# A change to a kernel

A Trainium2 kernel in raw Bass. Each change is traced through the code before it is run; then its result is given, and at the end why.

## The inputs

The reference program's inputs, by name, type and shape:

~~~text
x: float32 [8, 112, 256]
ctx_1024: float32 [8, 375, 256]
mask_SxS2_ik0: int32 [112, 375]
L0_attn_w_qkv: float32 [256, 768]
L0_attn_b_qkv: float32 [768]
L0_attn_w_out: float32 [256, 256]
L0_attn_b_out: float32 [256]
L0_xattn_Wq: float32 [256, 256]
L0_xattn_Wk: float32 [256, 256]
L0_xattn_Wv: float32 [256, 256]
L0_ffn_W1: float32 [1024, 256]
L0_ffn_b1: float32 [1024]
L0_ffn_W2: float32 [256, 1024]
L0_ffn_b2: float32 [256]
~~~

## The kernel

This version passes the check below. Parts that the changes do not touch are left out, as marked.

~~~python
from contextlib import ExitStack
import concourse.bass as bass
from concourse import mybir
ALU = mybir.AluOpType
ACT = mybir.ActivationFunctionType
AX = mybir.AxisListType
F32 = mybir.dt.float32
F32R = mybir.dt.float32r
BF16 = mybir.dt.bfloat16
I32 = mybir.dt.int32
B, S, D = 8, 112, 256
T = B * S
P = 128
KD = D // P
NH, DH = 16, 16
S2 = 375
CC, CP = 3, 125
F = 1024
FB = F // P
TC = 512
HALVES = 2
HB = B // HALVES
HT = HB * S
NG, GH = 4, 4
QUAD = 32
WARM, WARM_GAP = 30, 6
EDGE = S - 1 - 64
MAGIC = 0x5F3759DF
STRIDE, WINDOW = 32, 64
EPS = 1e-5
BIG = -1.0e30
PARTS = 3
QK = 6 * DH
QKM = QK + 2
Q_RUNS = [(0, 0, 3), (3, 0, 2), (5, 0, 1)]
K_RUNS = [(0, 0, 3), (3, 1, 2), (5, 2, 1)]
def build(nc, x, ctx_rows, ctx_cols, mask, w_qkv, b_qk, b_v, w_out, b_out, wq, wk, wv_t,
          w1_t, b1, w2_t, b2, eye, eye_b, k_ones, band, band_t, out):
    with ExitStack() as stack:
        def sb(name, shape, dt=F32, where=stack):
            return where.enter_context(nc.sbuf_tensor(name, shape, dt))
        def bank(name):
            return stack.enter_context(nc.psum_tensor(name, [P, 512], F32))
        def sem(name):
            return stack.enter_context(nc.semaphore(name))
# ... lines 46 to 56 left out
        bout_s = sb("bout_s", [S, D])
        b1_s = sb("b1_s", [P, FB])
        b2_s = sb("b2_s", [S, D])
        eye_s = sb("eye_s", [P, P])
# ... lines 61 to 93 left out
        w1_s = sb("w1_s", [P, KD, F])
        w2_s = sb("w2_s", [P, FB, D])
        w1_r = sb("w1_r", [P, KD, F], F32R)
        w2_r = sb("w2_r", [P, FB, D], F32R)
        wsum = sb("wsum", [P, 2, 4])
        thr = sb("thr", [P, 3, 2])
        low_s = sb("low_s", [P, 2, TC])
        with ExitStack() as first:
            wqkv_s = sb("wqkv_s", [P, KD, 3 * D], F32, first)
            wh_s = sb("wh_s", [P, KD, 3 * D], F32R, first)
            part_s = sb("part_s", [P, 4, PARTS, HT], BF16, first)
            rest_s = sb("rest_s", [P, 2, HT], F32, first)
        ctx_r = sb("ctx_r", [CP, B * CC, D])
        sc_s = sb("sc_s", [S, S2])
# ... lines 108 to 116 left out
            ctx_t = sb("ctx_t", [P, KD, B * S2], F32, early)
        xh_t = sb("xh_t", [P, KD, T], F32R)
        xl_t = sb("xl_t", [P, KD, T], F32R)
        h_s = sb("h_s", [P, 4, HT])
        hh_s = sb("hh_s", [P, FB, T], F32R)
        hl_s = sb("hl_s", [P, FB, T], F32R)
        parts_d = nc.dram_tensor("parts_d", (2, PARTS, P, 2, T), BF16, kind="Internal").ap()
        banks = [bank(f"bank{i}") for i in range(8)]
        def sems(names):
            return [sem(n) for n in names.split()]
        ld_eye, ld_x0, ld_x1, ld_qk, ld_v, ld_c, ld_wx = sems("ld_eye ld_x0 ld_x1 ld_qk ld_v ld_c ld_wx")
        ld_x = [ld_x0, ld_x1]
        ld_ctxt, ld_ctxr = sems("ld_ctxt0 ld_ctxt1 ld_ctxt2 ld_ctxt3"), sems("ld_ctxr0 ld_ctxr1 ld_ctxr2 ld_ctxr3")
        ld_w = sems("ld_w1 ld_w2")
        warm_ok, ones_ok, vones_ok, kones_ok, mask_ok, ovz_ok = sems("warm_ok ones_ok vones_ok kones_ok mask_ok ovz_ok")
        st_ok, mv_ok, var_ok, root_ok, xn_ok = sems("st_ok mv_ok var_ok root_ok xn_ok")
        wh_ok, wl_ok, xnl_ok = sems("wh_ok wl_ok xnl_ok")
        xnp_ok, xnt_ok, qkp_ok, p1_ok, r1_ok, p2_ok, p3_ok, vp_ok, v_ok, xb_ok = sems(
            "xnp_ok xnt_ok qkp_ok p1_ok r1_ok p2_ok p3_ok vp_ok v_ok xb_ok")
        pw_ok = sems("pw_ok0 pw_ok1 pw_ok2 pw_ok3")
        qk_ld = sems("qk_ld0 qk_ld1")
        wa_p, wa_ok, ws_ok, wsp_ok, thr_sum, thr_mean, thr_ok, low_ok, tern_ok = sems(
            "wa_p wa_ok ws_ok wsp_ok thr_sum thr_mean thr_ok low_ok tern_ok")
        s_ok, max_ok, mt_ok, sh_ok, sl_ok, shift_ld = sems("s_ok max_ok mt_ok sh_ok sl_ok shift_ld")
        woh_ok, wol_ok, otl_ok, ytl_ok = sems("woh_ok wol_ok otl_ok ytl_ok")
        st_p, exp_ok, pv_ok, ov_ok, op_ok, rec_ok, o_ok, otp_ok, ot_ok, ao_ok, x1_ok = sems(
            "st_p exp_ok pv_ok ov_ok op_ok rec_ok o_ok otp_ok ot_ok ao_ok x1_ok")
        xr_ok, xtp_ok, xt_ok, ttp_ok, tt_ok, s2_ok, sc_ok, nm2_ok, e2_ok, r2_ok = sems(
            "xr_ok xtp_ok xt_ok ttp_ok tt_ok s2_ok sc_ok nm2_ok e2_ok r2_ok")
        ptp_ok, pt_ok, yp_ok, yt_ok, co_ok, x2_ok = sems(
            "ptp_ok pt_ok yp_ok yt_ok co_ok x2_ok")
        x3p_ok, x3h_ok, x3l_ok, hp_ok, h_ok, hh_ok, hho_ok, hl_ok, f_ok, y2_ok, xb2_ok, st_out = sems(
            "x3p_ok x3h_ok x3l_ok hp_ok h_ok hh_ok hho_ok hl_ok f_ok y2_ok xb2_ok st_out")
        warm_s = x1_s[:, 0, :].bitcast(BF16)[:, 0:HT]
        def by_vector(h, f):
            return h == 1 and f % 2 == 1
        def after(eng, signal, count):
            if count > 0:
                eng.wait_ge(signal, count)
        V0, OV, OP, SMALL, AO = 4, 4, 5, 6, 7
        XT, TT, SC, YY, PT, CO = 0, 0, 1, 2, 3, 5
        HID = (6, 7)
        OUT = (4, 0, 1, 3)
        block = stack.enter_context(nc.Block())
        @block.sync
        def _(sp):
            for h in range(HALVES):
                sp.dma_start(x_s[:, HB * h:HB * h + HB, :],
                             x[HB * h:HB * h + HB].rearrange("b s d -> s b d")).then_inc(ld_x[h], 16)
                if h == 0:
                    sp.dma_start(wqkv_s[:, :, 0:2 * D],
                                 w_qkv[:, 0:2 * D].rearrange("(k p) e -> p k e", p=P)).then_inc(ld_qk, 16)
                    sp.dma_start(bqk_s[:], b_qk).then_inc(ld_qk, 16)
            sp.dma_start(wqkv_s[:, :, 2 * D:3 * D],
                         w_qkv[:, 2 * D:3 * D].rearrange("(k p) e -> p k e", p=P)).then_inc(ld_v, 16)
            sp.dma_start(bv_s[:], b_v.partition_broadcast(S)).then_inc(ld_v, 16)
            for dst, src in ((eyeb_s, eye_b), (band_s, band), (bandt_s, band_t), (mask_i, mask),
                             (bout_s, b_out.partition_broadcast(S)), (b2_s, b2.partition_broadcast(S)), (b1_s, b1)):
                sp.dma_start(dst[:], src).then_inc(ld_c, 16)
            sp.dma_start(k_st[QK:QKM].rearrange("p h t -> p (h t)"), k_ones).then_inc(kones_ok, 16)
            for w, src in ((wq_s, wq), (wk_s, wk), (wvt_s, wv_t), (wout_s, w_out)):
                sp.dma_start(w[:], src.rearrange("(k p) e -> p k e", p=P)).then_inc(ld_wx, 16)
            def stack_parts(h, side, i):
                for m in (2 * side, 2 * side + 1):
                    sp.wait_ge(pw_ok[m], 16 * (h + 1))
                dst, runs = ((q_st, Q_RUNS), (k_st, K_RUNS))[side]
                row, part, count = runs[i]
                toks = slice(HT * h, HT * h + HT)
                if side == 0:
                    src = parts_d[0, part:part + count, :, :, toks].rearrange("c (d g) k t -> (c d) (g k) t", d=DH)
                else:
                    src = parts_d[1, part, :, :, toks].rearrange(
                        "(d g) k t -> d (g k) t", d=DH).unsqueeze(0).to_broadcast([count, DH, NH, HT])
                sp.dma_start(dst[DH * row:DH * (row + count), :, toks], src).then_inc(qk_ld[h], 16)
            def parts_to_dram(n):
                h, m = n // 4, n % 4
                sp.wait_ge(p3_ok, n + 1)
                sp.dma_start(parts_d[m // 2, :, :, m % 2, HT * h:HT * h + HT].rearrange("c p t -> p c t"),
                             part_s[:, m]).then_inc(pw_ok[m], 16)
            for n in range(4):
# ... lines 197 to 202 left out
            for b in range(B):
                sp.wait_ge(sl_ok, b + 1)
                for r in range(2):
                    sp.dma_start(q_st[QK + r:QK + r + 1, :, S * b:S * b + S],
                                 shift[:, r, :]).then_inc(shift_ld, 16)
                for side, i in (((0, 0),), ((0, 1), (0, 2), (1, 0)), ((1, 1), (1, 2)))[b] if b < 3 else ():
                    stack_parts(1, side, i)
            for b in range(B):
                sp.wait_ge(y2_ok, b + 1)
                sp.dma_start(out[b], x_s[:, b, :]).then_inc(st_out, 16)
            sp.wait_ge(st_out, 16 * B)
        @block.gpsimd
        def _(pool):
            def ternary(i):
                pool.wait_ge(thr_ok, 2)
                w, t = ((w1_s, w1_r), (w2_s, w2_r))[i]
                wf = w[:].rearrange("p a b -> p (a b)")
                tf = t[:].rearrange("p a b -> p (a b)")
                for c in range(KD * F // TC):
                    n = KD * F // TC * i + c
                    sl = slice(TC * c, TC * c + TC)
                    after(pool, tern_ok, n - 1)
                    pool.tensor_scalar(low_s[:, c % 2, :], wf[:, sl], thr[:, 2, i:i + 1], None, ALU.is_lt).then_inc(low_ok, 1)
                    pool.tensor_scalar(wf[:, sl], wf[:, sl], thr[:, 1, i:i + 1], None, ALU.is_gt).then_inc(low_ok, 1)
                    pool.wait_ge(low_ok, 2 * n + 2)
                    pool.tensor_tensor(tf[:, sl], wf[:, sl], low_s[:, c % 2, :], ALU.subtract).then_inc(tern_ok, 1)
            pool.memset(warm_s, 0.0).then_inc(warm_ok, 1)
            pool.dma_start(eye_s[:], eye).then_inc(ld_eye, 16)
            for c in range(5):
                cols = slice(P * c, P * c + P) if c < 4 else slice(2 * D, 3 * D)
                pool.wait_ge(wh_ok, c + 1)
                pool.tensor_tensor(wl_s[:, :, cols], wqkv_s[:, :, cols], wh_s[:, :, cols].bitcast(F32),
                                   ALU.subtract).then_inc(wl_ok, 1)
            for n in range(8):
                pool.wait_ge(p2_ok, n + 1)
                pool.tensor_tensor(part_s[:, n % 4, 2, :], rest_s[:, n % 2, :], part_s[:, n % 4, 1, :],
                                   ALU.subtract).then_inc(p3_ok, 1)
                if n == 0:
                    pool.memset(ones_s[:], 1.0).then_inc(ones_ok, 1)
                    pool.memset(v_s[:, :, :, DH:DH + 1], 1.0).then_inc(vones_ok, 1)
            pool.wait_ge(woh_ok, 1)
            pool.tensor_tensor(wout_l[:], wout_s[:], wout_h[:].bitcast(F32), ALU.subtract).then_inc(wol_ok, 1)
            pool.wait_ge(ld_c, 16 * 7)
            pool.wait_ge(xn_ok, B)
# ... lines 247 to 249 left out
            pool.wait_ge(xnp_ok, 2 * KD)
            pool.tensor_tensor(wvt_l[:], wvt_s[:], wvt_h[:].bitcast(F32), ALU.subtract).then_inc(wol_ok, 1)
            def ctx_cols_load(c):
                cols = slice(2 * S2 * c, 2 * S2 * (c + 1))
                pool.dma_start(ctx_t[:, :, cols], ctx_cols[:, cols].rearrange("(k p) t -> p k t", p=P)).then_inc(ld_ctxt[c], 16)
            def ctx_rows_load(c):
                rows = slice(2 * CC * c, 2 * CC * (c + 1))
                pool.dma_start(ctx_r[:, rows, :],
                               ctx_rows.rearrange("(c p) d -> p c d", p=CP)[:, rows, :]).then_inc(ld_ctxr[c], 16)
            pool.wait_ge(shift_ld, 32 * 3)
            for k in range(KD):
                pool.dma_start(w1_s[:, k, :], w1_t[P * k:P * k + P, :]).then_inc(ld_w[0], 16)
            pool.wait_ge(shift_ld, 32 * 4)
            for k in range(KD):
                pool.dma_start(w2_s[:, FB // 2 * k:FB // 2 * (k + 1), :],
                               w2_t.rearrange("(k p) d -> p k d", p=P)[:, FB // 2 * k:FB // 2 * (k + 1), :]).then_inc(ld_w[1], 16)
            pool.wait_ge(qk_ld[1], 16 * (len(Q_RUNS) + len(K_RUNS)))
            pool.wait_ge(qkp_ok, 8)
            pool.wait_ge(vp_ok, B)
            ctx_cols_load(0)
            for c in range(HB):
                pool.wait_ge(shift_ld, 32 * (c + 5))
                if c + 1 < HB:
                    ctx_cols_load(c + 1)
                ctx_rows_load(c)
            pool.wait_ge(thr_sum, 1)
            pool.tensor_scalar(thr[:, 0, :], thr[:, 0, :], 1.0 / (F * D), 1e-8, ALU.mult, ALU.max).then_inc(thr_mean, 1)
            pool.wait_ge(thr_mean, 1)
            for j, c in ((1, 0.5), (2, -0.5)):
                pool.tensor_scalar(thr[:, j, :], thr[:, 0, :], c, None, ALU.mult).then_inc(thr_ok, 1)
            ternary(0)
            ternary(1)
            for b in range(B):
                pool.wait_ge(x2_ok, b + 1)
                pool.tensor_tensor(x_s[:, b, :], x1_s[:, b, :], b2_s[:], ALU.add).then_inc(xb2_ok, 1)
        @block.scalar
        def _(act):
            def wide(n, at=0):
                return banks[n][:, at:at + KD * S].rearrange("p (k s) -> p k s", k=KD)
            def rows_out(h):
                for k in range(KD):
                    act.wait_ge(xnp_ok, KD * h + k + 1)
                    act.copy(xnh_t[:, k, HT * h:HT * h + HT], banks[k][:, 0:HT]).then_inc(xnt_ok, 1)
            def first_part(n):
                act.wait_ge(qkp_ok, n + 1)
                after(act, pw_ok[n % 4], 16 * (n // 4))
                act.activation(part_s[:, n % 4, 0, :], banks[2 + n % 2][:, 0:HT], ACT.Identity,
                               bias=bqk_s[:, n % 4:n % 4 + 1]).then_inc(p1_ok, 1)
            def second_part(n):
                act.wait_ge(r1_ok, n + 1)
                act.copy(part_s[:, n % 4, 1, :], rest_s[:, n % 2, :]).then_inc(p2_ok, 1)
            for c in range(5):
                cols = slice(P * c, P * c + P) if c < 4 else slice(2 * D, 3 * D)
                act.wait_ge(*((ld_qk, 32) if c < 4 else (ld_v, 32)))
                act.copy(wh_s[:, :, cols], wqkv_s[:, :, cols]).then_inc(wh_ok, 1)
            rows_out(0)
            first_part(0)
            for n in range(1, 4):
                first_part(n)
                second_part(n - 1)
            second_part(3)
            rows_out(1)
            first_part(4)
            for n in range(5, 8):
                first_part(n)
# ... lines 315 to 320 left out
            def shift_high(b):
                act.wait_ge(mt_ok, b + 1)
                after(act, shift_ld, 32 * b)
                act.copy(shift[:, 0, :], banks[SMALL][0:NH, 0:S]).then_inc(sh_ok, 1)
            def values_out(b):
                act.wait_ge(pv_ok, NG * b + NG)
                after(act, op_ok, b)
                act.copy(ov_s[:], banks[OV][:, 0:NG * S].rearrange("p (g s) -> p g s", g=NG)).then_inc(ov_ok, 1)
            def probs(b, g):
                n = NG * b + g
                act.wait_ge(st_p, n + 1)
                after(act, pv_ok, n - 1)
                act.activation(pt_s[:, g % 2, :, :],
                               banks[2 + g % 2][0:S, 0:GH * S].rearrange("p (h s) -> p h s", h=GH),
                               ACT.Exp, scale=DH ** -0.5).then_inc(exp_ok, 1)
            def heads_out(b):
                act.wait_ge(otp_ok, b + 1)
                after(act, ao_ok, b)
                act.copy(ot_h[:], wide(SMALL)).then_inc(ot_ok, 1)
            def a_slot(b):
                if 0 <= b - 1 < B:
                    shift_high(b - 1)
                if 0 <= b - 3 < B:
                    values_out(b - 3)
                if 0 <= b - 2 < B:
                    probs(b - 2, 0)
                    probs(b - 2, 1)
                if 0 <= b - 3 < B:
                    heads_out(b - 3)
                if b == 3:
                    act.wait_ge(wol_ok, 1)
                    act.copy(wvt_h[:], wvt_s[:]).then_inc(woh_ok, 1)
                if 0 <= b - 2 < B:
                    probs(b - 2, 2)
                    probs(b - 2, 3)
            def norm_out(b):
                act.wait_ge(xtp_ok, b + 1)
                after(act, ttp_ok, b)
                act.copy(xt_s[:], wide(XT)).then_inc(xt_ok, 1)
            def query_out(b):
                act.wait_ge(ttp_ok, b + 1)
                after(act, s2_ok, b)
                act.copy(tt_s[:], wide(TT, KD * S)).then_inc(tt_ok, 1)
            def cross_probs(b):
                act.wait_ge(nm2_ok, b + 1)
                after(act, ptp_ok, b)
                after(act, r2_ok, b)
                act.activation(p2_s[:], sc_s[:], ACT.Exp, bias=red_s[:, 0:1],
                               accum_out=red_s[:, 1:2]).then_inc(e2_ok, 1)
            def probs_out(b):
                act.wait_ge(ptp_ok, b + 1)
                after(act, yp_ok, b)
                act.copy(p2t_s[:], banks[PT][0:CP, 0:CC * S].rearrange("p (c s) -> p c s", c=CC)).then_inc(pt_ok, 1)
            def context_out(b):
                act.wait_ge(yp_ok, b + 1)
                after(act, co_ok, b)
                act.copy(yt_h[:], wide(YY)).then_inc(yt_ok, 1)
            def x_slot(b):
                if 0 <= b - 1 < B:
                    probs_out(b - 1)
                if b + 1 < B:
                    norm_out(b + 1)
                if b < B:
                    cross_probs(b)
                if 0 <= b - 1 < B:
                    context_out(b - 1)
                if b + 1 < B:
                    query_out(b + 1)
            def ffn_in(h):
                for k in range(KD):
                    act.wait_ge(x3p_ok, KD * h + k + 1)
                    act.copy(xh_t[:, k, HT * h:HT * h + HT], banks[HID[k]][:, 0:HT]).then_inc(x3h_ok, 1)
            def ffn_hidden(h, f):
                n = FB * h + f
                act.wait_ge(hp_ok, n + 1)
                after(act, hl_ok, n - 3)
                act.activation(h_s[:, n % 4, :], banks[HID[n % 2]][:, 0:HT], ACT.Gelu,
                               bias=b1_s[:, f:f + 1]).then_inc(h_ok, 1)
                if f:
                    hidden_high(h, f - 1)
                if f == FB - 1:
                    hidden_high(h, f)
            def hidden_high(h, f):
                if not by_vector(h, f):
                    n = FB * h + f
                    act.wait_ge(h_ok, n + 1)
                    act.copy(hh_s[:, f, HT * h:HT * h + HT], h_s[:, n % 4, :]).then_inc(hh_ok, 1)
            for b in range(B):
                a_slot(b)
            shift_high(B - 1)
            values_out(B - 3)
            probs(B - 2, 0)
            probs(B - 2, 1)
            norm_out(0)
            heads_out(B - 3)
            probs(B - 2, 2)
            probs(B - 2, 3)
            query_out(0)
            values_out(B - 2)
            probs(B - 1, 0)
            probs(B - 1, 1)
            norm_out(1)
            cross_probs(0)
            heads_out(B - 2)
            probs(B - 1, 2)
            query_out(1)
            probs(B - 1, 3)
            values_out(B - 1)
            probs_out(0)
            norm_out(2)
            cross_probs(1)
            heads_out(B - 1)
            context_out(0)
            query_out(2)
            for b in range(2, B - 1):
                x_slot(b)
            act.wait_ge(ld_c, 16 * 7)
            probs_out(B - 2)
            ffn_in(0)
            cross_probs(B - 1)
            context_out(B - 2)
            act.wait_ge(s2_ok, B)
            ffn_hidden(0, 0)
            probs_out(B - 1)
            ffn_hidden(0, 1)
            ffn_hidden(0, 2)
            context_out(B - 1)
            for f in range(3, FB):
                ffn_hidden(0, f)
            ffn_in(1)
            for f in range(FB):
                ffn_hidden(1, f)
        @block.vector
        def _(dve):
            def row_stats(n, b):
                dve.bn_stats(stats[:, n, b, :], (x_s if n == 0 else x1_s)[:, b, :]).then_inc(st_ok, 1)
            def root_guess(n, h):
                cols = slice(HB * h, HB * h + HB)
                call = HALVES * n + h
                dve.wait_ge(st_ok, HB * (call + 1))
                for b in range(HB * h, HB * h + HB):
                    dve.bn_aggr(mv[:, n, b, :], stats[:, n, b, :]).then_inc(mv_ok, 1)
                dve.wait_ge(mv_ok, HB * (call + 1))
                v = var[:, n, cols]
                dve.tensor_scalar(v, mv[:, n, cols, 1], EPS, None, ALU.add).then_inc(var_ok, 1)
                dve.wait_ge(var_ok, call + 1)
                dve.tensor_scalar(root[:, n, 0, cols].bitcast(I32), v.bitcast(I32), -0.5, float(MAGIC),
                                  ALU.mult, ALU.add).then_inc(root_ok, 1)
            def newton_step(n, h, i):
                cols = slice(HB * h, HB * h + HB)
                v, y, done = var[:, n, cols], root[:, n, i, cols], 10 * (HALVES * n + h) + 3 * i
                dve.wait_ge(root_ok, done + 1)
                dve.tensor_tensor(tmp[:, 0, cols], y, y, ALU.mult).then_inc(root_ok, 1)
                dve.wait_ge(root_ok, done + 2)
                dve.scalar_tensor_tensor(tmp[:, 1, cols], tmp[:, 0, cols], -0.5, v,
                                         ALU.mult, ALU.mult).then_inc(root_ok, 1)
                dve.wait_ge(root_ok, done + 3)
                dve.scalar_tensor_tensor(root[:, n, i + 1, cols], tmp[:, 1, cols], 1.5, y,
                                         ALU.add, ALU.mult).then_inc(root_ok, 1)
            def inverse_root(n, h):
                root_guess(n, h)
                for i in range(3):
                    newton_step(n, h, i)
                dve.wait_ge(root_ok, 10 * (HALVES * n + h + 1))
            def normalize(dst, n, b, signal):
                dve.tensor_scalar(dst, (x_s if n == 0 else x1_s)[:, b, :], mv[:, n, b, 0:1], root[:, n, 3, b:b + 1],
                                  ALU.subtract, ALU.mult).then_inc(signal, 1)
            def remainder(n):
                dve.wait_ge(p1_ok, n + 1)
                after(dve, p3_ok, n - 1)
                dve.scalar_tensor_tensor(rest_s[:, n % 2, :], banks[2 + n % 2][:, 0:HT], bqk_s[:, n % 4:n % 4 + 1],
                                         part_s[:, n % 4, 0, :], ALU.add, ALU.subtract).then_inc(r1_ok, 1)
            def rows_low(h):
                for k in range(KD):
                    dve.wait_ge(xnt_ok, KD * h + k + 1)
                    dve.tensor_tensor(xnl_t[:, k, HT * h:HT * h + HT], banks[k][:, 0:HT],
                                      xnh_t[:, k, HT * h:HT * h + HT].bitcast(F32), ALU.subtract).then_inc(xnl_ok, 1)
            def add_value_bias(b):
                dve.wait_ge(ld_v, 32)
                dve.wait_ge(vp_ok, b + 1)
                dve.tensor_tensor(v_s[:, b, :, 0:DH],
                                  banks[V0 + b % 4][0:S, 0:D].rearrange("p (h d) -> p h d", h=NH),
                                  bv_s[:].rearrange("p (h d) -> p h d", h=NH), ALU.add).then_inc(v_ok, 1)
            dve.wait_ge(ld_x[0], 16)
            for b in range(HB):
                row_stats(0, b)
            inverse_root(0, 0)
            for b in range(HB):
                normalize(xn_s[:, b, :], 0, b, xn_ok)
            dve.wait_ge(ld_x[1], 16)
            for b in range(HB, B):
                row_stats(0, b)
            rows_low(0)
            root_guess(0, 1)
            newton_step(0, 1, 0)
            remainder(0)
            newton_step(0, 1, 1)
            remainder(1)
            newton_step(0, 1, 2)
            dve.wait_ge(root_ok, 10 * HALVES)
            normalize(xn_s[:, 4, :], 0, 4, xn_ok)
# ... lines 522 to 531 left out
            for n in range(4, 8):
                remainder(n)
            for b in range(HB, B):
                add_value_bias(b)
            def weight_sum(i, k):
                dve.wait_ge(ld_w[i], 32)
                n = KD * F // 4
                w = (w1_s, w2_s)[i]
                dve.tensor_reduce(wsum[:, i, k:k + 1], w[:].rearrange("p a b -> p (a b)")[:, n * k:n * k + n],
                                  AX.X, ALU.add, apply_absolute_value=True).then_inc(ws_ok, 1)
            def weight_totals():
                dve.wait_ge(wsp_ok, 1)
                dve.tensor_reduce(thr[:, 0, :], banks[AO][:, 0:8].rearrange("p (i k) -> p i k", k=4),
                                  AX.X, ALU.add).then_inc(thr_sum, 1)
            def low_part(low, high, bank_n, done, n, signal):
                dve.wait_ge(done, n + 1)
                dve.tensor_tensor(low[:], banks[bank_n][:, 0:KD * S].rearrange("p (k s) -> p k s", k=KD),
                                  high[:].bitcast(F32), ALU.subtract).then_inc(signal, 1)
            def clear_values_bank():
                dve.wait_ge(v_ok, B)
                dve.memset(banks[OV][:, 0:NG * S], 0.0).then_inc(ovz_ok, 1)
            def cross_mask():
                dve.wait_ge(ld_c, 16 * 7)
                dve.tensor_scalar(mask_s, mask_i[:], 0.0, BIG, ALU.is_equal, ALU.mult).then_inc(mask_ok, 1)
            def shift_low(b):
                dve.wait_ge(sh_ok, b + 1)
                dve.tensor_tensor(shift[:, 1, :], banks[SMALL][0:NH, 0:S], shift[:, 0, :], ALU.subtract).then_inc(sl_ok, 1)
            def row_max(b, g):
                dve.wait_ge(s_ok, NG * b + g + 1)
                if g == 0:
                    after(dve, mt_ok, b)
                dve.tensor_reduce(nmax[:, GH * g:GH * g + GH],
                                  banks[g % 2][0:S, 0:GH * S].rearrange("p (h s) -> p h s", h=GH),
                                  AX.X, ALU.max, negate=True).then_inc(max_ok, 1)
            def divide(b):
                dve.wait_ge(op_ok, b + 1)
                after(dve, otp_ok, b)
                o = banks[OP][0:S, :].rearrange("p (h d) -> p h d", d=QUAD)
                dve.reciprocal(rec_s[:], o[:, :, DH]).then_inc(rec_ok, 1)
                dve.wait_ge(rec_ok, b + 1)
                dve.tensor_tensor(o_s[:].rearrange("p (h d) -> p h d", h=NH), o[:, :, 0:DH],
                                  rec_s[:].unsqueeze(2).to_broadcast([S, NH, DH]), ALU.mult).then_inc(o_ok, 1)
            def heads_low(b):
                after(dve, ao_ok, b)
                low_part(ot_l, ot_h, SMALL, ot_ok, b, otl_ok)
            def context_low(b):
                after(dve, co_ok, b)
                low_part(yt_l, yt_h, YY, yt_ok, b, ytl_ok)
            def residual(b):
                dve.wait_ge(ao_ok, b + 1)
                dve.wait_ge(xb_ok, b + 1)
                dve.tensor_tensor(x1_s[:, b, :], banks[AO][0:S, 0:D], x_s[:, b, :], ALU.add).then_inc(x1_ok, 1)
                dve.wait_ge(x1_ok, b + 1)
                row_stats(1, b)
            def a_slot(b):
                if 0 <= b - 1 < B:
                    shift_low(b - 1)
                if b == B - 1:
                    weight_sum(1, 3)
                if b < B:
                    row_max(b, 0)
                if 0 <= b - 3 < B:
                    divide(b - 3)
                if b < B:
                    for g in range(1, NG):
                        row_max(b, g)
                        if b == 1 and g == 1:
                            clear_values_bank()
                        if 0 <= 3 * (b - 4) + g - 3 < 8 - (b == B - 1):
                            weight_sum((3 * (b - 4) + g - 3) // 4, (3 * (b - 4) + g - 3) % 4)
                        if 0 <= b - 3 and g == 2:
                            heads_low(b - 3)
                        if b == B - 1:
                            if g == 1:
                                root_guess(1, 0)
                            newton_step(1, 0, g - 1)
                if 0 <= b - 3 < B:
                    residual(b - 3)
            def norm_rows(b):
                after(dve, xtp_ok, b)
                normalize(xr_s[:], 1, b, xr_ok)
            def cross_max(b):
                dve.wait_ge(s2_ok, b + 1)
                after(dve, e2_ok, b)
                dve.scalar_tensor_tensor(sc_s[:], banks[SC][0:S, 0:S2], D ** -0.5, mask_s,
                                         ALU.mult, ALU.add).then_inc(sc_ok, 1)
                dve.wait_ge(sc_ok, b + 1)
                dve.tensor_reduce(red_s[:, 0:1], sc_s[:], AX.X, ALU.max, negate=True).then_inc(nm2_ok, 1)
            def cross_reciprocal(b):
                dve.wait_ge(e2_ok, b + 1)
                after(dve, x2_ok, b - 1)
                dve.reciprocal(rec2_s[:, b % 2:b % 2 + 1], red_s[:, 1:2]).then_inc(r2_ok, 1)
            def cross_residual(b):
                dve.wait_ge(co_ok, b + 1)
                dve.wait_ge(r2_ok, b + 1)
                dve.scalar_tensor_tensor(x1_s[:, b, :], banks[CO][0:S, 0:D], rec2_s[:, b % 2:b % 2 + 1],
                                         x1_s[:, b, :], ALU.mult, ALU.add).then_inc(x2_ok, 1)
                dve.wait_ge(x2_ok, b + 1)
                row_stats(2, b)
            def ffn_norm(b):
                dve.wait_ge(root_ok, 10 * (2 * HALVES + b // HB + 1))
                normalize(xn_s[:, b, :], 2, b, xn_ok)
            def ffn_in(h):
                for k in range(KD):
                    dve.wait_ge(x3h_ok, KD * h + k + 1)
                    dve.tensor_tensor(xl_t[:, k, HT * h:HT * h + HT], banks[HID[k]][:, 0:HT],
                                      xh_t[:, k, HT * h:HT * h + HT].bitcast(F32), ALU.subtract).then_inc(x3l_ok, 1)
            def ffn_hidden(h, f):
                n = FB * h + f
                toks = slice(HT * h, HT * h + HT)
                if by_vector(h, f):
                    dve.wait_ge(h_ok, n + 1)
                    dve.tensor_copy(hh_s[:, f, toks], h_s[:, n % 4, :]).then_inc(hho_ok, 1)
                    dve.wait_ge(hho_ok, f // 2 + 1)
                else:
                    dve.wait_ge(hh_ok, f + 1 if h == 0 else FB + f // 2 + 1)
                dve.tensor_tensor(hl_s[:, f, toks], h_s[:, n % 4, :], hh_s[:, f, toks].bitcast(F32),
                                  ALU.subtract).then_inc(hl_ok, 1)
            def ffn_out(b):
                dve.wait_ge(f_ok, b + 1)
                dve.wait_ge(xb2_ok, b + 1)
                dve.tensor_tensor(x_s[:, b, :], banks[OUT[b % 4]][0:S, 0:D], x_s[:, b, :], ALU.add).then_inc(y2_ok, 1)
            for b in range(B):
                a_slot(b)
            dve.wait_ge(root_ok, 10 * (HALVES + 1))
            norm_rows(0)
            shift_low(B - 1)
            divide(B - 3)
            cross_mask()
            weight_totals()
            norm_rows(1)
            heads_low(B - 3)
            residual(B - 3)
            divide(B - 2)
            cross_max(0)
            cross_reciprocal(0)
            norm_rows(2)
            heads_low(B - 2)
            residual(B - 2)
            divide(B - 1)
            cross_max(1)
            norm_rows(3)
            heads_low(B - 1)
            cross_reciprocal(1)
            context_low(0)
            residual(B - 1)
            cross_residual(0)
            root_guess(1, 1)
            cross_max(2)
            newton_step(1, 1, 0)
            cross_reciprocal(2)
            newton_step(1, 1, 1)
            context_low(1)
            newton_step(1, 1, 2)
            dve.wait_ge(root_ok, 10 * 2 * HALVES)
            norm_rows(4)
            cross_residual(1)
            for b in (3, 4):
                cross_max(b)
                norm_rows(b + 2)
                cross_reciprocal(b)
                context_low(b - 1)
                cross_residual(b - 1)
            cross_max(5)
            root_guess(2, 0)
            norm_rows(7)
            cross_reciprocal(5)
            newton_step(2, 0, 0)
            context_low(4)
            newton_step(2, 0, 1)
            cross_residual(4)
            dve.wait_ge(xnp_ok, 4)
            cross_max(6)
            newton_step(2, 0, 2)
            ffn_norm(0)
            cross_reciprocal(6)
            ffn_norm(1)
            context_low(5)
            ffn_norm(2)
            cross_residual(5)
            ffn_norm(3)
            cross_max(7)
            ffn_in(0)
            cross_reciprocal(7)
            context_low(6)
            cross_residual(6)
            for f in range(2):
                ffn_hidden(0, f)
            context_low(7)
            cross_residual(7)
            root_guess(2, 1)
            for f in range(2, 5):
                ffn_hidden(0, f)
                newton_step(2, 1, f - 2)
            for f in range(5, FB):
                ffn_hidden(0, f)
                ffn_norm(f - 1)
            ffn_norm(7)
            ffn_in(1)
            for f in range(FB):
                if f == 2:
                    ffn_out(2)
                if f == 0:
                    ffn_out(0)
                    ffn_out(1)
                ffn_hidden(1, f)
            for b in range(HB - 1, B):
                ffn_out(b)
        @block.tensor
        def _(pe):
            def rows_to_columns(h, first, signal, to=(0, 1)):
                for k in range(KD):
                    for i in range(HB):
                        pe.wait_ge(xn_ok, first + HB * h + i + 1)
                        if first == 0:
                            after(pe, xnl_ok, KD * h)
                        mm = pe.transpose(banks[to[k]][:, S * i:S * i + S],
                                          xn_s[:, HB * h + i, P * k:P * k + P], eye_s[0:S, 0:S])
                    mm.then_inc(signal, 1)
            def split_over_k(out, lhs, rhs):
                for k in range(KD):
                    mm = pe.matmul(out, lhs(k), rhs(k), start=(k == 0), stop=(k == KD - 1))
                return mm
            def exact_product(out, left, right, late, late_low=None):
                products = ((0, 0), (1, 0), (0, 1)) if late == "right" else ((0, 0), (0, 1), (1, 0))
                for i, (a, b) in enumerate(products):
                    if i == 2 and late_low:
                        pe.wait_ge(*late_low)
                    for k in range(KD):
                        mm = pe.matmul(out, left[a](k), right[b](k), start=(i == 0 and k == 0),
                                       stop=(i == 2 and k == KD - 1))
                return mm
            def both(high, low, a, b):
                return [lambda k: high[:, k, a:b], lambda k: low[:, k, a:b]]
            def query_key_block(n):
                h, m = n // 4, n % 4
                after(pe, r1_ok, n - 1)
                pe.wait_ge(wh_ok, m + 1)
                pe.wait_ge(wl_ok, m + 1)
                exact_product(banks[2 + n % 2][:, 0:HT], both(wh_s, wl_s, P * m, P * m + P),
                              both(xnh_t, xnl_t, HT * h, HT * h + HT), "right",
                              (xnl_ok, KD * (h + 1))).then_inc(qkp_ok, 1)
            def value_rows(b):
                after(pe, v_ok, b - 3)
                pe.wait_ge(wh_ok, 5)
                pe.wait_ge(wl_ok, 5)
                exact_product(banks[V0 + b % 4][0:S, 0:D], both(xnh_t, xnl_t, S * b, S * b + S),
                              both(wh_s, wl_s, 2 * D, 3 * D), "left",
                              (xnl_ok, KD * (b // HB + 1))).then_inc(vp_ok, 1)
            def keep_warm(count):
                for _ in range(count):
                    pe.matmul(banks[AO][:, 0:HT], warm_s[:, 0:P], warm_s, start=True, stop=True)
            pe.wait_ge(warm_ok, 1)
            keep_warm(WARM)
# ... lines 786 to 796 left out
            for n in range(4, 8):
                query_key_block(n)
            for b in range(HB, B):
                value_rows(b)
            def query_key_weights(m):
                split_over_k(banks[m][:, 0:D], lambda k: wq_s[:, k, P * m:P * m + P],
                             lambda k: wk_s[:, k, :]).then_inc(wa_p, 1)
# ... lines 804 to 809 left out
            def masked_scores(bank, mask, left, right, toks, g, deep, signal):
                s = banks[bank][0:S, 0:GH * S]
                for i in range(GH):
                    pe.matmul(s[:, S * i:S * i + S], left[0:deep, GH * g + i, toks], right[0:deep, GH * g + i, toks],
                              start=(i == 0), stop=False)
                heads = s.rearrange("p (h s) -> p h s", h=GH)
                for a in (0, S - EDGE):
                    mm = pe.matmul(heads[:, :, a:a + EDGE], eyeb_s[0:S, 0:S],
                                   mask[:, a:a + EDGE].unsqueeze(1).to_broadcast([S, GH, EDGE]), start=False, stop=(a > 0))
                mm.then_inc(signal, 1)
            def scores(b, g):
                after(pe, max_ok, NG * b + g - 1)
                masked_scores(g % 2, band_s, q_st, k_st, slice(S * b, S * b + S), g, QK, s_ok)
            def scores_t(b, g):
                if g == 0:
                    pe.wait_ge(shift_ld, 32 * (b + 1))
                after(pe, exp_ok, NG * b + g - 1)
                masked_scores(2 + g % 2, bandt_s, k_st, q_st, slice(S * b, S * b + S), g, QKM, st_p)
            def values(b, g):
                pe.wait_ge(exp_ok, NG * b + g + 1)
                if g == 0:
                    after(pe, ov_ok, b)
                for i in range(GH):
                    mm = pe.matmul(banks[OV][QUAD * i:QUAD * i + DH + 1, S * g:S * g + S], v_s[:, b, GH * g + i, :],
                                   pt_s[:, g % 2, i, :], start=True, stop=True)
                mm.then_inc(pv_ok, 1)
            def values_to_rows(b):
                pe.wait_ge(ov_ok, b + 1)
                after(pe, o_ok, b)
                for g in range(NG):
                    mm = pe.transpose(banks[OP][0:S, P * g:P * g + P], ov_s[:, g, :], eye_s[:])
                mm.then_inc(op_ok, 1)
            def heads_to_columns(b):
                pe.wait_ge(o_ok, b + 1)
                pe.wait_ge(sl_ok, min(B, b + 3))
                for k in range(KD):
                    mm = pe.transpose(banks[SMALL][:, S * k:S * k + S], o_s[:, P * k:P * k + P], eye_s[0:S, 0:S])
                mm.then_inc(otp_ok, 1)
            def max_to_columns(b):
                pe.wait_ge(max_ok, NG * b + NG)
                after(pe, sl_ok, b)
                after(pe, otl_ok, b - 2)
                pe.transpose(banks[SMALL][0:NH, 0:S], nmax[:], eye_s[0:S, 0:S]).then_inc(mt_ok, 1)
            def project(b):
                pe.wait_ge(ot_ok, b + 1)
                after(pe, x1_ok, b)
                pe.wait_ge(wol_ok, 1)
                exact_product(banks[AO][0:S, 0:D], both(ot_h, ot_l, 0, S), both(wout_h, wout_l, 0, D), "left",
                              (otl_ok, b + 1)).then_inc(ao_ok, 1)
            def weight_sums():
                pe.wait_ge(ws_ok, 8)
                pe.wait_ge(ones_ok, 1)
                pe.wait_ge(x1_ok, 5)
                pe.matmul(banks[AO][:, 0:8], ones_s[:], wsum[:].rearrange("p a b -> p (a b)"),
                          start=True, stop=True).then_inc(wsp_ok, 1)
            def a_slot(b):
                for g in range(NG):
                    if b < B:
                        scores(b, g)
                    if b < 2:
                        keep_warm(1)
                    if 0 <= b - 2 < B:
                        scores_t(b - 2, g)
                        if g:
                            if b == 2 and g == 1:
                                pe.wait_ge(ovz_ok, 1)
                                pe.wait_ge(vones_ok, 1)
                            values(b - 2, g - 1)
                    if 0 <= b - 3 < B:
                        if g == 0:
                            values_to_rows(b - 3)
                        if g == 1:
                            heads_to_columns(b - 3)
                        if g == 3:
                            project(b - 3)
                if 0 <= b - 2 < B:
                    values(b - 2, NG - 1)
                if b < B:
                    max_to_columns(b)
            def norm_to_columns(b):
                pe.wait_ge(xr_ok, b + 1)
                after(pe, tt_ok, b)
                for k in range(KD):
                    mm = pe.transpose(banks[XT][:, S * k:S * k + S], xr_s[:, P * k:P * k + P], eye_s[0:S, 0:S])
                mm.then_inc(xtp_ok, 1)
            def queries(b):
                pe.wait_ge(xt_ok, b + 1)
                for m in range(KD):
                    mm = split_over_k(banks[TT][:, S * (KD + m):S * (KD + m + 1)], lambda k: wa_s[:, k, P * m:P * m + P],
                                      lambda k: xt_s[:, k, :])
                mm.then_inc(ttp_ok, 1)
            def cross_scores(b):
                pe.wait_ge(tt_ok, b + 1)
                pe.wait_ge(ld_ctxt[b // 2], 16)
                after(pe, sc_ok, b)
                split_over_k(banks[SC][0:S, 0:S2], lambda k: tt_s[:, k, :],
                             lambda k: ctx_t[:, k, S2 * b:S2 * b + S2]).then_inc(s2_ok, 1)
            def probs_to_columns(b):
                pe.wait_ge(e2_ok, b + 1)
                after(pe, pt_ok, b)
                for c in range(CC):
                    mm = pe.transpose(banks[PT][0:CP, S * c:S * c + S], p2_s[:, CP * c:CP * c + CP], eye_s[0:S, 0:S])
                mm.then_inc(ptp_ok, 1)
            def weighted_context(b):
                pe.wait_ge(pt_ok, b + 1)
                pe.wait_ge(ld_ctxr[b // 2], 16)
                after(pe, ytl_ok, b)
                for m in range(KD):
                    for c in range(CC):
                        mm = pe.matmul(banks[YY][:, S * m:S * m + S], ctx_r[:, b * CC + c, P * m:P * m + P],
                                       p2t_s[:, c, :], start=(c == 0), stop=(c == CC - 1))
                mm.then_inc(yp_ok, 1)
            def cross_project(b):
                pe.wait_ge(yt_ok, b + 1)
                after(pe, x2_ok, b)
                pe.wait_ge(wol_ok, 2)
                exact_product(banks[CO][0:S, 0:D], both(yt_h, yt_l, 0, S), both(wvt_h, wvt_l, 0, D), "left",
                              (ytl_ok, b + 1)).then_inc(co_ok, 1)
            def x_slot(b):
                if 0 <= b - 1 < B:
                    probs_to_columns(b - 1)
                if b < B:
                    cross_scores(b)
                if b + 1 < B:
                    norm_to_columns(b + 1)
                if 0 <= b - 1 < B:
                    weighted_context(b - 1)
                if b + 1 < B:
                    queries(b + 1)
                if 0 <= b - 1 < B:
                    cross_project(b - 1)
            def ffn_in(h):
                after(pe, h_ok, FB * h)
                rows_to_columns(h, B, x3p_ok, HID)
            def ffn_hidden(h, f):
                n = FB * h + f
                if f == 0:
                    pe.wait_ge(x3l_ok, KD * h + KD)
                after(pe, h_ok, n - 1)
                for k in range(KD):
                    for j, part in enumerate((xh_t, xl_t)):
                        mm = pe.matmul(banks[HID[n % 2]][:, 0:HT], w1_r[:, k, P * f:P * f + P],
                                       part[:, k, HT * h:HT * h + HT], start=(k == 0 and j == 0),
                                       stop=(k == KD - 1 and j == 1))
                mm.then_inc(hp_ok, 1)
            def ffn_out(b):
                after(pe, y2_ok, b - 3)
                for f in range(FB):
                    pe.wait_ge(hl_ok, FB * (b // HB) + f + 1)
                    for j, part in enumerate((hh_s, hl_s)):
                        mm = pe.matmul(banks[OUT[b % 4]][0:S, 0:D], part[:, f, S * b:S * b + S], w2_r[:, f, :],
                                       start=(f == 0 and j == 0), stop=(f == FB - 1 and j == 1))
                mm.then_inc(f_ok, 1)
            pe.wait_ge(ld_c, 16 * 7)
            pe.wait_ge(kones_ok, 16)
            pe.wait_ge(wa_ok, KD)
            pe.wait_ge(r1_ok, 8)
            for b in range(B):
                if b % HB == 0:
                    pe.wait_ge(qk_ld[b // HB], 16 * (len(Q_RUNS) + len(K_RUNS)))
                a_slot(b)
            scores_t(B - 2, 0)
            values_to_rows(B - 3)
            weight_sums()
            scores_t(B - 2, 1)
            values(B - 2, 0)
            norm_to_columns(0)
            heads_to_columns(B - 3)
            scores_t(B - 2, 2)
            values(B - 2, 1)
            scores_t(B - 2, 3)
            values(B - 2, 2)
            pe.wait_ge(thr_sum, 1)
            project(B - 3)
            queries(0)
            values(B - 2, 3)
            scores_t(B - 1, 0)
            values_to_rows(B - 2)
            cross_scores(0)
            scores_t(B - 1, 1)
# ... lines 990 to 1016 left out
            pe.wait_ge(tern_ok, KD * F // TC)
            ffn_hidden(0, 0)
            cross_project(B - 2)
            ffn_hidden(0, 1)
            probs_to_columns(B - 1)
            ffn_hidden(0, 2)
            weighted_context(B - 1)
            ffn_hidden(0, 3)
            cross_project(B - 1)
            for f in range(4, FB):
                ffn_hidden(0, f)
            pe.wait_ge(tern_ok, 2 * KD * F // TC)
            pe.wait_ge(tt_ok, B)
# ... lines 1030 to 1033 left out
            ffn_out(1)
            ffn_hidden(1, 0)
            ffn_hidden(1, 1)
            ffn_out(2)
            for f in range(2, FB):
                ffn_hidden(1, f)
            for b in range(HB - 1, B):
                ffn_out(b)
def kernel(**inputs):
# ... lines 1043 to 1045 left out
    def rows(a):
        return np.ascontiguousarray(a)
# ... lines 1048 to 1056 left out
    arrays = {
# ... lines 1058 to 1069 left out
        "w1_t": rows(np.asarray(inputs["L0_ffn_W1"]).T),
        "b1": rows(np.asarray(inputs["L0_ffn_b1"]).reshape(FB, P).T),
        "w2_t": rows(np.asarray(inputs["L0_ffn_W2"]).T),
        "b2": rows(inputs["L0_ffn_b2"]),
# ... lines 1074 to 1080 left out
    aps = {name: nc.dram_tensor(name, a.shape, mybir.dt.from_np(a.dtype), kind="ExternalInput").ap()
           for name, a in arrays.items()}
    out = nc.dram_tensor("out", (B, S, D), F32, kind="ExternalOutput").ap()
# ... lines 1084 to 1086 left out
~~~

## The check

Each version is built for the chip and then run in the instruction-level simulator with its race detector on. The run must end, and the outputs must be finite and agree with the reference within bounds. A version can fail by a data race, a semaphore race, a deadlock, NaN or inf, wrong values, a read of memory that it has not written, or a refusal by the build. The simulator fills memory that was never written with NaN and refuses most reads of bytes that still belong to an earlier tile. The race detector takes semaphore waits and drains, with what follows from them, as order. Queue order serves between TensorE's matmuls and transposes, except in the row-tile case below; on another engine it does not order a compute instruction's write after an earlier compute instruction's read, whatever the distance. It also counts as data races, when nothing orders them, two engines on one PSUM bank and 32-partition quadrant, reads included; two matmuls from different row tiles of one tiling mode into one bank and quadrant; and two Pool instructions in which different Q7 cores both read or both write the same 16 partitions, the cores being counted from each operand's start partition. A wait on an engine's compute instruction covers its earlier compute instructions. Most reads of SBUF or PSUM bytes last written under another tensor's name are refused, padding included.

## Change 1, to the kernel above

~~~diff
--- before.py
+++ after.py
@@ -145,17 +145,24 @@
             "xr_ok xtp_ok xt_ok ttp_ok tt_ok s2_ok sc_ok nm2_ok e2_ok r2_ok")
         ptp_ok, pt_ok, yp_ok, yt_ok, co_ok, x2_ok = sems(
             "ptp_ok pt_ok yp_ok yt_ok co_ok x2_ok")
-        x3p_ok, x3h_ok, x3l_ok, hp_ok, h_ok, hh_ok, hho_ok, hl_ok, f_ok, y2_ok, xb2_ok, st_out = sems(
-            "x3p_ok x3h_ok x3l_ok hp_ok h_ok hh_ok hho_ok hl_ok f_ok y2_ok xb2_ok st_out")
+        x3p_ok, x3h_ok, x3l_ok, hp_ok, h_ok, hh_ok, hho_ok, hl_ok, hlp_ok, f_ok, y2_ok, xb2_ok, st_out = sems(
+            "x3p_ok x3h_ok x3l_ok hp_ok h_ok hh_ok hho_ok hl_ok hlp_ok f_ok y2_ok xb2_ok st_out")
         warm_s = x1_s[:, 0, :].bitcast(BF16)[:, 0:HT]
         def by_vector(h, f):
             return h == 1 and f % 2 == 1
+        def wait_low(eng, n):
+            if n in POOL_LOW:
+                eng.wait_ge(hlp_ok, POOL_LOW.index(n) + 1)
+            else:
+                eng.wait_ge(hl_ok, n + 1 - sum(m < n for m in POOL_LOW))
         def after(eng, signal, count):
             if count > 0:
                 eng.wait_ge(signal, count)
         V0, OV, OP, SMALL, AO = 4, 4, 5, 6, 7
         XT, TT, SC, YY, PT, CO = 0, 0, 1, 2, 3, 5
         HID = (6, 7)
+        SUM_STEPS = [(4, 2), (4, 3), (5, 1), (5, 2), (5, 3), (6, 1), (6, 2), (6, 3)]
+        POOL_LOW = (2, 4)
         OUT = (4, 0, 1, 3)
         block = stack.enter_context(nc.Block())
         @block.sync
@@ -280,6 +287,11 @@
             ternary(0)
             ternary(1)
             for b in range(B):
+                if b == B - 1:
+                    for n in POOL_LOW:
+                        pool.wait_ge(hh_ok, n + 1)
+                        pool.tensor_tensor(hl_s[:, n, 0:HT], h_s[:, n % 4, :], hh_s[:, n, 0:HT].bitcast(F32),
+                                           ALU.subtract).then_inc(hlp_ok, 1)
                 pool.wait_ge(x2_ok, b + 1)
                 pool.tensor_tensor(x_s[:, b, :], x1_s[:, b, :], b2_s[:], ALU.add).then_inc(xb2_ok, 1)
         @block.scalar
@@ -393,7 +405,8 @@
             def ffn_hidden(h, f):
                 n = FB * h + f
                 act.wait_ge(hp_ok, n + 1)
-                after(act, hl_ok, n - 3)
+                if n >= 4:
+                    wait_low(act, n - 4)
                 act.activation(h_s[:, n % 4, :], banks[HID[n % 2]][:, 0:HT], ACT.Gelu,
                                bias=b1_s[:, f:f + 1]).then_inc(h_ok, 1)
                 if f:
@@ -429,8 +442,8 @@
             probs_out(0)
             norm_out(2)
             cross_probs(1)
+            context_out(0)
             heads_out(B - 1)
-            context_out(0)
             query_out(2)
             for b in range(2, B - 1):
                 x_slot(b)
@@ -586,8 +599,6 @@
             def a_slot(b):
                 if 0 <= b - 1 < B:
                     shift_low(b - 1)
-                if b == B - 1:
-                    weight_sum(1, 3)
                 if b < B:
                     row_max(b, 0)
                 if 0 <= b - 3 < B:
@@ -597,9 +608,9 @@
                         row_max(b, g)
                         if b == 1 and g == 1:
                             clear_values_bank()
-                        if 0 <= 3 * (b - 4) + g - 3 < 8 - (b == B - 1):
-                            weight_sum((3 * (b - 4) + g - 3) // 4, (3 * (b - 4) + g - 3) % 4)
-                        if 0 <= b - 3 and g == 2:
+                        if (b, g) in SUM_STEPS:
+                            weight_sum(*divmod(SUM_STEPS.index((b, g)), 4))
+                        if b >= 3 and g == 2:
                             heads_low(b - 3)
                         if b == B - 1:
                             if g == 1:
@@ -653,9 +664,9 @@
                 dve.tensor_tensor(x_s[:, b, :], banks[OUT[b % 4]][0:S, 0:D], x_s[:, b, :], ALU.add).then_inc(y2_ok, 1)
             for b in range(B):
                 a_slot(b)
+            shift_low(B - 1)
             dve.wait_ge(root_ok, 10 * (HALVES + 1))
             norm_rows(0)
-            shift_low(B - 1)
             divide(B - 3)
             cross_mask()
             weight_totals()
@@ -676,8 +687,8 @@
             context_low(0)
             residual(B - 1)
             cross_residual(0)
+            cross_max(2)
             root_guess(1, 1)
-            cross_max(2)
             newton_step(1, 1, 0)
             cross_reciprocal(2)
             newton_step(1, 1, 1)
@@ -696,8 +707,8 @@
             root_guess(2, 0)
             norm_rows(7)
             cross_reciprocal(5)
+            context_low(4)
             newton_step(2, 0, 0)
-            context_low(4)
             newton_step(2, 0, 1)
             cross_residual(4)
             dve.wait_ge(xnp_ok, 4)
@@ -720,12 +731,16 @@
             context_low(7)
             cross_residual(7)
             root_guess(2, 1)
-            for f in range(2, 5):
-                ffn_hidden(0, f)
-                newton_step(2, 1, f - 2)
-            for f in range(5, FB):
-                ffn_hidden(0, f)
-                ffn_norm(f - 1)
+            newton_step(2, 1, 0)
+            ffn_hidden(0, 3)
+            newton_step(2, 1, 1)
+            ffn_hidden(0, 5)
+            newton_step(2, 1, 2)
+            ffn_norm(4)
+            ffn_hidden(0, 6)
+            ffn_norm(5)
+            ffn_hidden(0, 7)
+            ffn_norm(6)
             ffn_norm(7)
             ffn_in(1)
             for f in range(FB):
@@ -955,7 +970,7 @@
             def ffn_out(b):
                 after(pe, y2_ok, b - 3)
                 for f in range(FB):
-                    pe.wait_ge(hl_ok, FB * (b // HB) + f + 1)
+                    wait_low(pe, FB * (b // HB) + f)
                     for j, part in enumerate((hh_s, hl_s)):
                         mm = pe.matmul(banks[OUT[b % 4]][0:S, 0:D], part[:, f, S * b:S * b + S], w2_r[:, f, :],
                                        start=(f == 0 and j == 0), stop=(f == FB - 1 and j == 1))
~~~

### Trace

1. The diff, in order.
- Semaphores: `hlp_ok` is added.
- Helpers: `wait_low`, `SUM_STEPS` and `POOL_LOW = (2, 4)` are added.
- Pool: before its last `xb2_ok` step it computes `hl_s[:, n, 0:HT]` for n = 2, 4, reading `h_s` and `hh_s`.
- Scalar: `after(act, hl_ok, n - 3)` becomes `wait_low(act, n - 4)`, and `context_out(0)` goes before `heads_out(B - 1)`.
- Vector: weight sums are rescheduled over `w1_s`, `w2_s`, `wsum` and `ws_ok`. `shift_low(B - 1)` precedes the `root_ok` wait. `cross_max(2)` and `context_low(4)` move one place earlier. FFN half 0 omits f = 2, 4, and its Newton steps and norms are re-interleaved.
- TensorE: `ffn_out` waits by `wait_low`.

2. Counts of the split signal. Vector's `hl_ok` order is now n = 0, 1, 3, 5, 6, 7, then 8 to 15, so the values are 1, 2, 3, 4, 5, 6, 7 to 14. `wait_low` gives n=0:1, n=1:2, n=3: 4-1 = 3, n=5: 6-2 = 4, n=7: 6, n=8: 7, n=15: 14. Pool gives `hlp_ok` 1 for n=2 and 2 for n=4, and `POOL_LOW.index(n) + 1` asks exactly that. Each semaphore has one incrementing engine, so no foreign increment can meet a wait.

3. Can Scalar overwrite an `h_s` slot that Pool still reads? Pool reads slot 2 (n=2) and slot 0 (n=4). Scalar n=6 waits `hlp_ok` 1 before rewriting slot 2. Scalar n=8 waits `hlp_ok` 2 before slot 0. Slot 0 at n=4 waits `hl_ok` 1, slot 3 at n=7 waits 3, and n=15 waits `hl_ok` 10 for n=11. The last half-1 Vector copies of odd f precede their subtracts through `hho_ok`. Every slot is covered.

4. Are Pool's inputs written? `pool.wait_ge(hh_ok, n + 1)` gives 3 and 5. In half 0 Scalar performs every `hidden_high` in f order, so 3 means f=2 is copied, and that copy itself waited for `h_ok` 3. Operands are SBUF only, start at partition 0 and span 128 partitions. The F32R output with a bitcast F32 input has the shape of the `wl_s` subtraction. The TensorE reader of `hl_s[:, 2]` waits `hlp_ok` 1, which also implies that `hh_s[:, 2]` is complete.

5. Does `hl_s` share bytes with an older tensor? It is allocated after `early` is closed, and other members of `early` are in left-out lines. `ctx_t` is 24000 bytes. `xh_t`, `xl_t`, `h_s` and `hh_s` take 7168*3 + 28672 = 50176 bytes before `hl_s`. `hh_ok` 3 implies Scalar passed `s2_ok` 8, and through `hp_ok` 3 it covers TensorE's earlier work. Pool also waited `x2_ok` 7, covering Vector up to `cross_residual(6)`. Only `context_low(7)`, `cross_residual(7)` and TensorE's last projection lie outside, and slots 0 and 1 of `hl_s` were already written before them. No printed line shows an overlap.

6. Can Pool's new waits close a cycle? Pool reaches them after `x2_ok` 7, met by `cross_residual(6)`, ahead of Vector's f=0. `hh_ok` 3 comes from Scalar f=3, needing `hp_ok` 4, while TensorE f=3 follows `weighted_context(7)`. That needs `probs_out(7)` (Scalar, after f=0) and `ytl_ok` 7 (Vector, before f=0). `hh_ok` 5 comes in Scalar f=5, which needs `hl_ok` 2 and `hp_ok` 6, behind `cross_project(7)`. That needs `yt_ok` 8 and `ytl_ok` 8. `context_out(7)` follows Scalar f=2, and `context_low(7)` follows Vector f=1, whose `hh_ok` 2 is issued in Scalar f=2. None waits for Pool's `hlp_ok`. Scalar f=6 then needs `hlp_ok` 1, available from `hh_ok` 3. The eighth `xb2_ok` is needed only by `ffn_out(7)`, so no cycle appears.

7. Vector's new FFN order. f=3 needs `hh_ok` 4 (Scalar f=4), f=5 needs 6 (Scalar f=6, needing `hlp_ok` 1), and f=6 needs 7 (Scalar f=7, needing `hl_ok` 3, already issued). The root chain starts at 50: the guess gives 51 and three steps give 60. `ffn_norm(4)` waits 10*(4+1+1) = 60, all issued before it. `xn_ok` still rises in row order 4 to 7. Each `tmp` reuse is fenced by the next `root_ok` wait.

8. Weight sums. The eight steps are (4,2), (4,3), (5,1), (5,2), (5,3), (6,1), (6,2), (6,3). `divmod` yields (0,0) to (0,3), then (1,0) to (1,3), so `ws_ok` reaches 8. Is the first load available? Slot 4 needs `ld_w[0]`, gated by `shift_ld` 96, which comes from `shift_low(0..2)` in slots 1 to 3. The first w2 sum at (5,3) needs `shift_ld` 128; `shift_low(3)` is in slot 4. Neither load waits on the sum that consumes it.

9. Vector moves. `shift_low(7)` needs `sh_ok` 8, from `max_to_columns(7)`, whose `max_ok` 32, `sl_ok` 7 and `otl_ok` 5 are all issued before it. `cross_max(2)` needs query 2, from norm 2, so it does not need `root_guess(1, 1)`. `context_low(4)` needs `yt_ok` 5. Scalar reaches it after `cross_probs(5)`, whose `nm2_ok` 6 comes from the earlier `cross_max(5)` and whose `r2_ok` 5 is older.

10. Scalar swap. `context_out(0)` waits `yp_ok` 1, and `heads_out(7)` now follows it. Does TensorE put `project(7)`, needing `ot_ok` 8, before `weighted_context(0)`? That would be a cycle. Those lines, 990 to 1016, are left out. `weighted_context(0)` itself needs `pt_ok` 1, from `probs_out(0)`, which Scalar issues earlier, and no output of `heads_out(7)`.

11. The swap also removes an implied order: `yt_ok` 1 used to imply `otp_ok` 8 and so `o_ok` 8, before `cross_project(0)` writes bank 5, which `divide(7)` reads. `heads_to_columns(7)` carries `pe.wait_ge(o_ok, b + 1)` on TensorE itself. Its place is also in the left-out lines, though the normal stage order has it ahead of `cross_project(0)`. The data banks differ: context uses 2, heads use 6.

12. `ffn_out` bank reuse. Its first wait at f=0 is still `hl_ok` 1, issued after `cross_max(7)`, so bank 1 has been read. Bank 0 has `tt_ok` 8. Step 2 covers the later f.

13. Printed lines give no fault. The riskiest new access is Pool's read of `h_s` slot 2, closed by Scalar's `hlp_ok` 1 wait at n=6. The residual risk is a deadlock from the swap against the unseen TensorE order, possible but not shown. The forecast is a pass.

Verdict before the run: it passes the check (chance of passing: 80 in 100).

### Result

The version passed the check.

## Why change 1 passed

A near version deadlocked:

~~~text
DeadlockException: Deadlock detected!
simulate(): machine quiescent with 19 timeline(s) still parked — deadlock:
  core 0 I-1055: parked on SemWait { wait: SyncWait { sync_type: semaphore, id: 150, ant_name: Some("wsp_ok"), wait_mode: sem_ge_imm, wait_value: Some(1), wait_reg: None }, receive_overhead_ns: 7 }
  core 0 I-147: parked on SemWait { wait: SyncWait { sync_type: semaphore, id: 203, ant_name: Some("y2_ok"), wait_mode: sem_ge_imm, wait_value: Some(1), wait_reg: None }, receive_overhead_ns: 0 }
[cut]
~~~

From that version to this one:

~~~diff
--- before.py
+++ after.py
@@ -162,5 +162,5 @@
         XT, TT, SC, YY, PT, CO = 0, 0, 1, 2, 3, 5
         HID = (6, 7)
-        SUM_STEPS = [(4, 3), (5, 0), (5, 1), (5, 2), (5, 3), (6, 1), (6, 2), (6, 3)]
+        SUM_STEPS = [(4, 2), (4, 3), (5, 1), (5, 2), (5, 3), (6, 1), (6, 2), (6, 3)]
         POOL_LOW = (2, 4)
         OUT = (4, 0, 1, 3)
~~~

The place most easily broken is the new table of weight sums. A sum is issued only where `if (b, g) in SUM_STEPS:` is tested, inside `for g in range(1, NG):`, so g is 1, 2 or 3. The change also deletes the separate `weight_sum(1, 3)`, so the table alone must supply all eight.

Every pair in the passing table has g from 1 to 3 and b from 4 to 6. Indices 0 to 7 become (0,0) to (0,3) and (1,0) to (1,3), and `ws_ok` reaches 8, as `pe.wait_ge(ws_ok, 8)` asks. Slot 4 already holds two sums, (4, 2) and (4, 3).

The near version had (5, 0) at index 1. No trip has g = 0, so `weight_sum(0, 1)` was never issued and `ws_ok` stopped at 7. TensorE's `weight_sums()` then never raised `wsp_ok`. The message shows an instruction parked on `wsp_ok` at 1, likely Vector's `dve.wait_ge(wsp_ok, 1)`, and another on `y2_ok` at 1, likely the output DMA queue further down. The rule comes from the code: a wait must be met by increments that the loop really issues.

The split signal also holds: `wait_low` counts six half-0 `hl_ok` increments and two `hlp_ok` ones, and Scalar at n = 6 and n = 8 waits for Pool before rewriting `h_s`.

The trace in hindsight. Step 8 decided it: it counted eight sums and `ws_ok` 8. It listed the pairs but did not test them against `range(1, NG)`, the very point on which the near version failed. One false word, in step 5: "Only `context_low(7)`, `cross_residual(7)` and TensorE's last projection lie outside". The wait for `x2_ok` 7 does not cover `row_stats(2, 6)` either, which Vector issues after that increment; this does not alter the verdict. Steps 10 and 11 rested on the left-out TensorE order, and step 5 on the left-out members of `early`. The pass settles, for the simulator, that the `context_out(0)` swap makes no deadlock, that bank 5 is not raced, and that `hl_s` meets no unordered older access. It settles nothing about the chip.

To carry over. When a formula that picks loop trips becomes a table of trips, check each entry against the loop's actual range, here g from 1 to 3, and count the increments issued against the wait that needs them.
